# A change to a kernel

A Trainium2 kernel in raw Bass. Each change is traced through the code before it is run; then its result is given, and at the end why.

## The inputs

From the reference program:

~~~python
kernel_name = 'mk_cond_seq_d2_seqx_r8_66cf1c'
~~~

The reference program's inputs, by name, type and shape:

~~~text
x: float32 [32, 128, 128]
cond_256: float32 [32, 32]
fside_BxS_0: float32 [32, 128]
L0_cond_norm_w: float32 [128, 32]
L0_cond_up_w: float32 [1024, 128]
L0_cond_down_w: float32 [128, 512]
L1_cond_W_t1: float32 [128, 32]
L1_cond_b_t1: float32 [128]
L1_cond_W_t2: float32 [128, 128]
L1_cond_b_t2: float32 [128]
L1_cond_W_c: float32 [768, 128]
L1_cond_b_c: float32 [768]
L1_cond_W_qkv: float32 [384, 128]
L1_cond_b_qkv: float32 [384]
L1_cond_W_o: float32 [128, 128]
L1_cond_b_o: float32 [128]
L1_cond_W_f1: float32 [512, 128]
L1_cond_b_f1: float32 [512]
L1_cond_W_f2: float32 [128, 512]
L1_cond_b_f2: float32 [128]
~~~

## The kernel

This version passes the check below. Parts that the changes do not touch are left out, as marked.

~~~python
from contextlib import ExitStack
import numpy as np
import concourse.bass as bass
from concourse import mybir
F32 = mybir.dt.float32
BF16 = mybir.dt.bfloat16
ALU = mybir.AluOpType
ACT = mybir.ActivationFunctionType
X_AXIS = mybir.AxisListType.X
P = 128
B = 32
D = 128
C = 32
FF = 512
FC = FF // P
NH = 16
DH = D // NH
GRP = 4
GT = GRP * P
NG = B // GRP
NQ = 4
HQ = NH // NQ
VW = 32
Q_PART = [0, 0, 0, 1, 1, 2]
K_PART = [0, 1, 2, 0, 1, 0]
K_MAX = DH * len(Q_PART)
K_EXP = K_MAX + 3
BF16_ONES = float(np.array([0x3F803F80], np.uint32).view(np.float32)[0])
ROUND = 1.5 * 2.0 ** 23
EARLY = dict(up=2 * FF, down=FF, eye=P, scale_fside=B, b_t1=1, b_t2=1, t2=D)
LATE = dict(cw=6 * D, b_c=6, wq=D, wk=D, wv=D, wo=D, f1=FF, f2=FF, b_q=1, b_k=1, b_v=1, b_o=1,
            b_f1=FC, b_f2=1)
def columns(widths):
    at, out = 0, {}
    for name, w in widths.items():
        out[name] = (at, at + w)
        at += w
    return out, at
EARLY_AT, EARLY_W = columns(EARLY)
LATE_AT, LATE_W = columns(LATE)
class Count:
    def __init__(self, eng, i, width):
        self.eng, self.i, self.width, self.kept = eng, i, width, {}
        self.static = isinstance(i, int)
    def at(self, c, times=1, plus=0, now=False):
        by, add = self.width * times, c * times + plus
        if self.static:
            return by * self.i + add
        if (by, add) not in self.kept:
            self.kept[by, add] = self.eng.snap(self.i * by + add)
            if now:
                self.eng.to_reg(self.kept[by, add])
        return self.kept[by, add]
    def per(self, width):
        other = Count(self.eng, self.i, width)
        other.kept = self.kept
        return other
    def live(self, c, total):
        return not self.static or 0 <= self.width * self.i + c < total
def passes(eng, width, first, last, total, body):
    for i in range(first):
        body(Count(eng, i, width))
    with eng.Fori(first, last) as i:
        body(Count(eng, i, width))
    for i in range(last, total):
        body(Count(eng, i, width))
def build(nc, x, early, late, cond, out):
    x_d = x.rearrange("b t d -> t b d")
    out_d = out.rearrange("b t d -> t b d")
    with ExitStack() as ctx:
        def sb(name, shape, dt=F32):
            return ctx.enter_context(nc.sbuf_tensor(name, shape, dt))
        def sem(name):
            return ctx.enter_context(nc.semaphore(name))
        def sems(name, n):
            return [sem(f"{name}{k}") for k in range(n)]
        x_tok = sb("x_tok", [P, B * D])
        w_early = sb("w_early", [P, EARLY_W])
        w_late = sb("w_late", [P, LATE_W])
        w_cond = sb("w_cond", [C, B + D + D])
        def we(name):
            a, b = EARLY_AT[name]
            return w_early[:, a:b]
        def wl(name):
            a, b = LATE_AT[name]
            return w_late[:, a:b]
        eye = we("eye")
        eye_b = sb("eye_b", [P, P], BF16)
        ones = sb("ones", [P, P])
        scale0 = sb("scale0", [D, B])
        t1 = sb("t1", [D, B])
        t2 = sb("t2", [D, B])
        c_act = sb("c_act", [D, B])
        mods = sb("mods", [D, 6, B])
        w_abs = sb("w_abs", [P, 1])
        w_step = sb("w_step", [P, 1])
# ... lines 97 to 99 left out
        w_tern = sb("w_tern", [P, FF], BF16)
        w_ternT = sb("w_ternT", [P, FC, D], BF16)
        ssq = sb("ssq", [P, B])
        ms = sb("ms", [P, B])
        half = sb("half", [P, B])
        rstd0 = sb("rstd0", [P, B])
# ... lines 106 to 127 left out
        q_f = sb("q_f", [D, GT])
        k_f = sb("k_f", [D, GT])
        q_rest = sb("q_rest", [D, GT])
        k_rest = sb("k_rest", [D, GT])
        q_part = sb("q_part", [D, 3, GT], BF16)
        k_part = sb("k_part", [D, 3, GT], BF16)
        q_st = [sb(f"q_st{n}", [64, NH, GT], BF16) for n in range(2)]
        k_st = [sb(f"k_st{n}", [64, NH, GT], BF16) for n in range(2)]
        v_aug = sb("v_aug", [P, 2, GRP, NH, VW])
# ... lines 137 to 144 left out
        oT = sb("oT", [D, B * P])
# ... lines 146 to 149 left out
        psum = ctx.enter_context(nc.psum_tensor("psum", [P, 8, 512], F32))
        def bank(n):
            return psum[:, n, :]
        x_loaded, early_loaded, late_loaded, cond_loaded = sem("x_loaded"), sem("early_loaded"), sem("late_loaded"), sem("cond_loaded")
        const_set, half_set, eye_b_set, kv_const_set = sem("const_set"), sem("half_set"), sem("eye_b_set"), sem("kv_const_set")
        scale0_mm, scale0_set, t1_mm, t1_set, t2_mm, t2_set, c_set, mods_mm, mods_set = (
            sem(n) for n in ("scale0_mm", "scale0_set", "t1_mm", "t1_set", "t2_mm", "t2_set", "c_set", "mods_mm", "mods_set"))
        wabs_set, wabs_mm, wstep_set, winv_set, wrnd_set, wint_set, wtern_set, wternT_mm, wternT_set = (
            sem(n) for n in ("wabs_set", "wabs_mm", "wstep_set", "winv_set", "wrnd_set", "wint_set", "wtern_set", "wternT_mm", "wternT_set"))
        ssq_act, ssq_dve, ms_set, rstd0_set = sem("ssq_act"), sem("ssq_dve"), sem("ms_set"), sem("rstd0_set")
        a_xn, a_xT, a_h0T, a_gate_mm, a_val_mm, a_gate, a_hid, a_amax, a_qstep, a_qscale, a_ystep, a_hrnd, a_hint, a_hintT_mm, a_hintT, a_y_mm, a_x1, a_stats, a_mv, a_ln, a_lnT, a_h1T = (
            sem("a_" + n) for n in ("xn", "xT", "h0T", "gate_mm", "val_mm", "gate", "hid", "amax", "qstep", "qscale", "ystep", "hrnd", "hint", "hintT_mm", "hintT", "y_mm", "x1", "stats", "mv", "ln", "lnT", "h1T"))
        g_var, g_mean, g_rstd, g_shift, g_h1T, g_q_mm, g_k_mm, g_v_mm, g_q, g_k, g_q0, g_k0, g_v, g_split = (
            sem("g_" + n) for n in ("var", "mean", "rstd", "shift", "h1T", "q_mm", "k_mm", "v_mm", "q", "k", "q0", "k0", "v", "split"))
# ... lines 164 to 170 left out
        block = ctx.enter_context(nc.Block())
        def mm(o, w, m, start=True, stop=True):
            return nc.tensor.matmul(o, w, m, start=start, stop=stop)
        def tile_cols(t, off, n=1):
            return t[:, off:off + n * D] if isinstance(off, int) else t[:, bass.ds(off, n * D)]
        def col(t, c):
            return t[:, c:c + 1] if isinstance(c, int) else t[:, bass.ds(c, 1)]
        @block.sync
        def _(sp):
            sp.dma_start(w_cond[:, :], cond).then_inc(cond_loaded, 16)
            for g in range(0, NG, 2):
                sp.dma_start(x_tok[:, g * GT:(g + 2) * GT], x_d[:, g * GRP:(g + 2) * GRP, :]).then_inc(x_loaded, 16)
            sp.dma_start(w_late[:, :], late).then_inc(late_loaded, 16)
            def stack_q(g, rows):
                for r in rows:
                    sp.dma_start(q_st[g % 2][DH * r:DH * r + DH, :, :], q_part[:, Q_PART[r], :]).then_inc(q_stacked, 16)
            def stack_k(g, rows):
                for r in rows:
                    sp.dma_start(k_st[g % 2][DH * r:DH * r + DH, :, :], k_part[:, K_PART[r], :]).then_inc(k_stacked, 16)
            def attention(t):
                two = t.per(2)
                for j in range(8):
                    b = j - 8
                    g = (j + 1) // 4 - 1
                    stacks = two.live(g, NG)
                    def send_max():
                        if t.live(b + 1, B):
                            n = (b + 1) % 8
                            transposed = t.at(b + 2, now=True)
                            sp.wait_ge(b_mT, transposed)
                            sp.dma_start(q_st[n // 4][K_MAX:K_EXP, :, (n % 4) * P:(n % 4 + 1) * P],
                                         m_T[:, n % 2, :]).then_inc(m_stacked, 16)
                    if j % 4 == 3:
                        send_max()
                        if stacks:
                            ready, exps_done = two.at(g + 1, now=True), t.at(b + 1, now=True)
                            sp.wait_ge(g_q0, ready)
                            if two.live(g - 2, NG):
                                sp.wait_ge(b_s2[3], exps_done)
                            stack_q(g, [0, 1, 2])
                    elif j % 4 == 0:
                        if stacks:
                            ready = two.at(g + 1, now=True)
                            sp.wait_ge(g_q_split, ready)
                            stack_q(g, [3])
                        send_max()
                        if stacks:
                            stack_q(g, [4, 5])
                            sp.wait_ge(g_k0, ready)
                            stack_k(g, [0, 3, 5])
                    elif j % 4 == 1:
                        if stacks:
                            ready = two.at(g + 1, now=True)
                            sp.wait_ge(g_k_split, ready)
                            stack_k(g, [1])
                        send_max()
                        if stacks:
                            stack_k(g, [4, 2])
                    else:
                        send_max()
            sp.wait_ge(kv_const_set, 4)
            passes(sp, 8, 2, 4, 5, attention)
            def store(t):
                if t.live(-3, NG):
                    g = t.at(-3, GRP, now=True)
                    sp.wait_ge(c_out, t.at(-2))
                    dst = out_d[:, g:g + GRP, :] if t.static else out_d[:, bass.ds(g, GRP), :]
                    sp.dma_start(dst, out_t[:, :, :]).then_inc(stored, 16)
            passes(sp, 1, 4, 8, NG + 3, store)
            sp.wait_ge(stored, 16 * NG)
        @block.tensor
        def _(pe):
            pe.wait_ge(cond_loaded, 16)
            mm(bank(0)[:, 0:B], w_cond[:, B:B + D], w_cond[:, 0:B]).then_inc(scale0_mm, 1)
            mm(bank(1)[:, 0:B], w_cond[:, B + D:B + 2 * D], w_cond[:, 0:B]).then_inc(t1_mm, 1)
            pe.wait_ge(const_set, 1)
            pe.wait_ge(wabs_set, 1)
            mm(bank(2)[:, 0:1], ones[:, :], w_abs[:, :]).then_inc(wabs_mm, 1)
            pe.wait_ge(t1_set, 1)
            mm(bank(3)[:, 0:B], we("t2"), t1[:, :]).then_inc(t2_mm, 1)
            pe.wait_ge(wtern_set, 1)
            pe.wait_ge(eye_b_set, 1)
            for f in range(FC):
                last = nc.tensor.transpose(bank(4).bitcast(BF16)[:, f * P:(f + 1) * P], w_tern[:, f * P:(f + 1) * P], eye_b[:, :])
            last.then_inc(wternT_mm, 1)
            pe.wait_ge(c_set, 1)
            pe.wait_ge(late_loaded, 16)
            for n in range(6):
                last = mm(bank(5)[:, n * B:(n + 1) * B], wl("cw")[:, n * D:(n + 1) * D], c_act[:, :])
            last.then_inc(mods_mm, 1)
            pe.wait_ge(mods_set, 6)
            pe.wait_ge(wternT_set, 1)
            pe.wait_ge(scale0_set, 1)
            def gated_mlp(t):
                for j in range(4):
                    if t.live(j - 1, B):
                        pe.wait_ge(a_xn, t.at(j))
                        if t.live(j - 2, B):
                            pe.wait_ge(a_h0T, t.at(j - 1))
                        nc.tensor.transpose(bank(0)[:, 0:P], xn0[:, (j - 1) % 2, :], eye).then_inc(a_xT, 1)
                    if t.live(j - 2, B):
                        n = j % 2
                        pe.wait_ge(a_h0T, t.at(j - 1))
                        if t.live(j - 4, B):
                            pe.wait_ge(a_gate, t.at(j - 3))
                        mm(bank(1 + n), h0T[:, n, :], we("up")[:, FF:2 * FF]).then_inc(a_gate_mm, 1)
                    if t.live(j - 12, B):
                        pe.wait_ge(a_ln, t.at(j - 11))
                        if t.live(j - 13, B):
                            pe.wait_ge(a_h1T, t.at(j - 12))
                        nc.tensor.transpose(bank(7)[:, 0:P], xn_tile[:, j % 2, :], eye).then_inc(a_lnT, 1)
                    if t.live(j - 4, B):
                        n = j % 2
                        pe.wait_ge(a_hint, t.at(j - 3))
                        if t.live(j - 5, B):
                            pe.wait_ge(a_hintT, t.at(j - 4))
                        for f in range(FC):
                            last = nc.tensor.transpose(bank(5).bitcast(BF16)[:, f * P:(f + 1) * P],
                                                       hint[:, n, f * P:(f + 1) * P], eye_b[:, :])
                        last.then_inc(a_hintT_mm, 1)
                    if t.live(j - 2, B):
                        n = j % 2
                        if t.live(j - 4, B):
                            pe.wait_ge(a_hid, t.at(j - 3))
                        mm(bank(3 + n), h0T[:, n, :], we("up")[:, 0:FF]).then_inc(a_val_mm, 1)
                    if t.live(j - 5, B):
                        n = (j - 5) % 2
                        pe.wait_ge(a_hintT, t.at(j - 4))
                        if t.live(j - 6, B):
                            pe.wait_ge(a_x1, t.at(j - 5))
                        for f in range(FC):
                            last = mm(bank(6)[:, 0:D], hintT[:, n, f, :], w_ternT[:, f, :], f == 0, f == FC - 1)
                        last.then_inc(a_y_mm, 1)
                    if t.static and t.i == 9 and j == 0:
                        pe.wait_ge(g_h1T, 1)
                        pe.wait_ge(a_gate, B)
                        mm(bank(1), wl("wq"), h1T[:, :, :]).then_inc(g_q_mm, 1)
                        mm(bank(2), wl("wk"), h1T[:, :, :]).then_inc(g_k_mm, 1)
            passes(pe, 4, 3, 8, 11, gated_mlp)
            pe.wait_ge(a_h1T, B)
            pe.wait_ge(g_k, 1)
            def scores(c, q, sem_, k_rows, base):
                qs, ks, t0 = q_st[c // 4], k_st[c // 4], (c % 4) * P
# ... lines 314 to 361 left out
                    def to_features(c):
                        pe.wait_ge(b_otok, t.at(c + 1))
                        nc.tensor.transpose(bank(7)[:, 0:P], o_tok[:, :, :, :].rearrange("p a b c -> p (a b c)"), eye).then_inc(b_oT_mm, 1)
# ... lines 365 to 369 left out
                    def wait_for_max():
                        if t.live(b + 1, B):
                            pe.wait_ge(b_m, t.at(b + 2))
# ... lines 373 to 484 left out
            passes(pe, 1, 4, 8, NG + 3, mlp)
        @block.scalar
        def _(act):
            act.dma_start(w_early[:, :], early).then_inc(early_loaded, 16)
            act.wait_ge(t1_mm, 1)
            act.wait_ge(early_loaded, 16)
            nc.scalar.activation(t1[:, :], bank(1)[:, 0:B], ACT.Silu, bias=we("b_t1")).then_inc(t1_set, 1)
            act.wait_ge(t2_set, 1)
            nc.scalar.activation(c_act[:, :], t2[:, :], ACT.Silu).then_inc(c_set, 1)
            act.wait_ge(x_loaded, 16 * (NG // 2))
            with act.Fori(0, B // 2) as i:
                nc.scalar.activation(tile_cols(oT, i * D), tile_cols(x_tok, i * D), ACT.Square,
                                     accum_out=col(ssq, i)).then_inc(ssq_act, 1)
            def gated_mlp(t):
                for j in range(4):
                    if t.live(j - 2, B):
                        n = j % 2
                        act.wait_ge(a_gate_mm, t.at(j - 1))
                        if t.live(j - 4, B):
                            act.wait_ge(a_hid, t.at(j - 3))
                        nc.scalar.activation(gate[:, n, :], bank(1 + n), ACT.Gelu).then_inc(a_gate, 1)
                    if t.live(j - 1, B):
                        act.wait_ge(a_xT, t.at(j))
                        if t.live(j - 3, B):
                            act.wait_ge(a_val_mm, t.at(j - 2))
                        nc.scalar.activation(h0T[:, (j - 1) % 2, :], bank(0)[:, 0:P], ACT.Copy,
                                             scale=col(scale0, t.at(j - 1))).then_inc(a_h0T, 1)
                    if t.live(j - 11, B):
                        m = (j - 11) % 4
                        if m == 0:
                            act.wait_ge(g_shift, t.per(1).at(-1))
                        if t.live(j - 13, B):
                            act.wait_ge(a_lnT, t.at(j - 12))
                        nc.scalar.activation(xn_tile[:, (j - 11) % 2, :], tile_cols(x_tok, t.at(j - 11, D)), ACT.Identity,
                                             scale=rstd[:, m:m + 1], bias=shift[:, m:m + 1]).then_inc(a_ln, 1)
                    if t.live(j - 3, B):
                        n, m = (j - 3) % 2, (j - 3) % 4
                        act.wait_ge(a_qscale, t.at(j - 2))
                        if t.live(j - 5, B):
                            act.wait_ge(a_hint, t.at(j - 4))
                        nc.scalar.activation(hrnd[:, n, :], hid[:, n, :], ACT.Copy, bias=ROUND,
                                             scale=qscale[:, m:m + 1]).then_inc(a_hrnd, 1)
                    if t.live(j - 12, B):
                        act.wait_ge(a_lnT, t.at(j - 11))
                        nc.scalar.activation(tile_cols(oT, t.at(j - 12, P)), bank(7)[:, 0:P], ACT.Identity,
                                             bias=col(mods[:, 1, :], t.at(j - 12)), scale=col(mods[:, 0, :], t.at(j - 12))).then_inc(a_h1T, 1)
                    if t.static and t.i == 9 and j == 0:
                        act.wait_ge(late_loaded, 16)
                        act.wait_ge(g_q_mm, 1)
                        nc.scalar.activation(q_f[:, :], bank(1), ACT.Identity, bias=wl("b_q")).then_inc(g_q, 1)
                        act.wait_ge(g_k_mm, 1)
                        nc.scalar.activation(k_f[:, :], bank(2), ACT.Identity, bias=wl("b_k")).then_inc(g_k, 1)
            act.wait_ge(mods_set, 6)
            act.wait_ge(scale0_set, 1)
            passes(act, 4, 3, 8, 11, gated_mlp)
            def attention(t):
                two = t.per(2)
                for j in range(8):
# ... lines 543 to 570 left out
                    if j % 4 == 3 and two.live(g, NG) and not first_group:
                        act.wait_ge(g_k_mm, two.at(g + 1))
                        if two.live(g - 1, NG):
                            act.wait_ge(g_k_split, two.at(g))
                        nc.scalar.activation(k_f[:, :], bank(6), ACT.Identity, bias=wl("b_k")).then_inc(g_k, 1)
                    if j % 4 == 0 and two.live(g - 1, NG):
                        act.wait_ge(g_v_mm, two.at(g))
                        if t.static and t.i == 0:
                            act.wait_ge(kv_const_set, 4)
                        nc.scalar.copy(v_aug[:, (g - 1) % 2, :, :, 0:DH].rearrange("p s h d -> p (s h) d"),
                                       bank(6).rearrange("p (sh d) -> p sh d", d=DH)).then_inc(g_v, 1)
                    if on:
                        exps(3)
# ... lines 584 to 594 left out
            def mlp(t):
                if t.live(-2, NG):
                    for f in range(FC):
# ... lines 598 to 600 left out
                        nc.scalar.activation(g_act[:, f, :], bank(2 + f % 2), ACT.Gelu_apprx_tanh,
                                             bias=wl("b_f1")[:, f:f + 1]).then_inc(c_gelu[f], 1)
            passes(act, 1, 4, 8, NG + 3, mlp)
        @block.vector
        def _(dve):
            v = nc.vector
            v.memset(ones[:, :], 1.0).then_inc(const_set, 1)
            v.memset(half[:, :], -0.5).then_inc(half_set, 1)
            v.memset(round_c[:, :], ROUND).then_inc(half_set, 1)
            v.memset(zero_c[:, :], 0.0).then_inc(half_set, 1)
            v.memset(eps_c[:, :], 1e-5).then_inc(half_set, 1)
            dve.wait_ge(early_loaded, 16)
            v.tensor_copy(eye_b[:, :], eye).then_inc(eye_b_set, 1)
            v.tensor_reduce(w_abs[:, :], we("down"), X_AXIS, ALU.add, apply_absolute_value=True).then_inc(wabs_set, 1)
            dve.wait_ge(scale0_mm, 1)
            v.tensor_scalar(scale0[:, :], bank(0)[:, 0:B], 1.0, None, ALU.add).then_inc(scale0_set, 1)
            dve.wait_ge(wabs_mm, 1)
            v.tensor_scalar(w_step[:, :], bank(2)[:, 0:1], 1.0 / (D * FF), 1e-5, ALU.mult, ALU.max).then_inc(wstep_set, 1)
            dve.wait_ge(wstep_set, 1)
            v.reciprocal(w_inv[:, :], w_step[:, :]).then_inc(winv_set, 1)
            dve.wait_ge(winv_set, 1)
            v.tensor_scalar(w_rnd[:, :], we("down"), w_inv[:, :], ROUND, ALU.mult, ALU.add).then_inc(wrnd_set, 1)
            dve.wait_ge(wrnd_set, 1)
            v.tensor_scalar(w_int[:, :], w_rnd[:, :], -ROUND, 1.0, ALU.add, ALU.min).then_inc(wint_set, 1)
            dve.wait_ge(wint_set, 1)
            v.tensor_scalar(w_tern[:, :], w_int[:, :], -1.0, None, ALU.max).then_inc(wtern_set, 1)
            dve.wait_ge(t2_mm, 1)
            v.scalar_tensor_tensor(t2[:, :], bank(3)[:, 0:B], we("b_t2"), we("scale_fside"), ALU.add, ALU.add).then_inc(t2_set, 1)
            dve.wait_ge(wternT_mm, 1)
            v.tensor_copy(w_ternT[:, :, :].rearrange("p a b -> p (a b)"), bank(4).bitcast(BF16)[:, 0:FF]).then_inc(wternT_set, 1)
            dve.wait_ge(x_loaded, 16 * (NG // 2))
            for b in range(B // 2, B):
                v.tensor_tensor_reduce(tile_cols(oT, b * D), tile_cols(x_tok, b * D), tile_cols(x_tok, b * D), 1.0, 0.0,
                                       ALU.mult, ALU.add, col(ssq, b)).then_inc(ssq_dve, 1)
            dve.wait_ge(ssq_dve, B // 2)
            dve.wait_ge(ssq_act, B // 2)
            v.tensor_scalar(ms[:, :], ssq[:, :], 1.0 / D, 1e-6, ALU.mult, ALU.add).then_inc(ms_set, 1)
            dve.wait_ge(mods_mm, 1)
            dve.wait_ge(late_loaded, 16)
            for n in range(6):
                v.tensor_scalar(mods[:, n, :], bank(5)[:, n * B:(n + 1) * B], wl("b_c")[:, n:n + 1], None, ALU.add).then_inc(mods_set, 1)
            def first_part(ready, full, part, split, stacked, done, t, g):
                dve.wait_ge(ready, t.at(g + 1))
                if t.live(g - 1, NG):
                    dve.wait_ge(split, t.at(g))
                    dve.wait_ge(stacked, t.at(g, 16 * 6))
                v.tensor_copy(part[:, 0, :], full[:, :]).then_inc(done, 1)
            def gated_mlp(t):
                for j in range(4):
                    if t.live(j - 4, B):
                        n = j % 2
                        dve.wait_ge(a_hintT_mm, t.at(j - 3))
                        if t.live(j - 6, B):
                            dve.wait_ge(a_y_mm, t.at(j - 5))
                            dve.wait_ge(a_x1, t.at(j - 5))
                        v.tensor_copy(hintT[:, n, :, :].rearrange("p a b -> p (a b)"), bank(5).bitcast(BF16)[:, 0:FF]).then_inc(a_hintT, 1)
                    elif t.live(j - 6, B):
                        dve.wait_ge(a_x1, t.at(j - 5))
                    if t.live(j - 6, B):
                        v.bn_stats(stats[:, j % 2, :], tile_cols(x_tok, t.at(j - 6, D))).then_inc(a_stats, 1)
                    if t.live(j - 2, B):
                        n, m = j % 2, (j - 2) % 4
# ... lines 663 to 675 left out
                    if t.live(j - 2, B):
# ... lines 677 to 684 left out
                        v.reciprocal(qscale[:, m:m + 1], qstep[:, m:m + 1]).then_inc(a_qscale, 1)
                        v.tensor_scalar(ystep[:, m:m + 1], qstep[:, m:m + 1], w_step[:, :], None, ALU.mult).then_inc(a_ystep, 1)
                    elif t.live(j - 6, B):
                        dve.wait_ge(a_stats, t.at(j - 5))
                        if j == 2:
                            dve.wait_ge(g_mean, t.per(1).at(-1))
                    if t.live(j - 6, B):
                        m = (j - 6) % 4
                        v.bn_aggr(mv[:, m, :], stats[:, j % 2, :]).then_inc(a_mv, 1)
                    if t.static and t.i == 9 and j == 0:
                        first_part(g_q, q_f, q_part, None, None, g_q0, t.per(1), -9)
                        first_part(g_k, k_f, k_part, None, None, g_k0, t.per(1), -9)
            passes(dve, 4, 3, 8, 11, gated_mlp)
            def attention(t):
                two = t.per(2)
# ... lines 700 to 784 left out
        def _(pool):
            p = nc.gpsimd
            for n in range(2):
                p.memset(k_st[n][32:64, :, :].rearrange("p h t -> p (h t)").bitcast(F32), BF16_ONES).then_inc(kv_const_set, 1)
                pool.wait_ge(kv_const_set, n + 1)
            p.memset(v_aug[:, :, :, :, :].rearrange("p n s h c -> p (n s h c)"), 0.0).then_inc(kv_const_set, 1)
            pool.wait_ge(kv_const_set, 3)
            p.memset(v_aug[:, :, :, :, DH:DH + 1].rearrange("p n s h c -> p (n s h) c"), 1.0).then_inc(kv_const_set, 1)
            pool.wait_ge(half_set, 4)
            pool.wait_ge(ms_set, 1)
            p.tensor_tensor(rstd0[:, :], ms[:, :], half[:, :], ALU.pow).then_inc(rstd0_set, 1)
            pool.wait_ge(rstd0_set, 1)
            def other_parts(t, g):
                for full, part, rest, ready, done in ((q_f, q_part, q_rest, g_q0, g_q_split), (k_f, k_part, k_rest, g_k0, g_k_split)):
                    pool.wait_ge(ready, t.at(g + 1))
                    p.tensor_tensor(rest[:, :], full[:, :], part[:, 0, :], ALU.subtract).then_inc(g_split, 1)
                    k = 4 if full is k_f else 2
                    pool.wait_ge(g_split, t.at(g, 4, k - 1))
                    p.tensor_tensor(part[:, 1, :], rest[:, :], zero_c[:, :].to_broadcast([P, GT]), ALU.add).then_inc(g_split, 1)
                    pool.wait_ge(g_split, t.at(g, 4, k))
                    p.tensor_tensor(part[:, 2, :], rest[:, :], part[:, 1, :], ALU.subtract).then_inc(done, 1)
            def group_h1T(off):
                p.tensor_tensor(h1T[:, :, :].rearrange("p s t -> p (s t)"), tile_cols(oT, off, GRP),
                                zero_c[:, :].to_broadcast([P, GT]), ALU.add).then_inc(g_h1T, 1)
            def gated_mlp(t):
                for j in range(4):
                    ln, one = j == 2 and t.live(-8, B), t.per(1)
                    if ln:
                        if t.live(-12, B):
                            pool.wait_ge(g_shift, one.at(-2))
                        pool.wait_ge(a_mv, t.at(-4))
                        p.tensor_tensor(var_e[:, :], mv[:, :, 1], eps_c[:, :].to_broadcast([P, GRP]), ALU.add).then_inc(g_var, 1)
                        p.tensor_tensor(neg_mean[:, :], zero_c[:, :].to_broadcast([P, GRP]), mv[:, :, 0], ALU.subtract).then_inc(g_mean, 1)
                    if t.live(j, B):
                        if t.live(j - 2, B):
                            pool.wait_ge(a_xT, t.at(j - 1))
                        p.tensor_tensor(xn0[:, j % 2, :], tile_cols(x_tok, t.at(j, D)),
                                        col(rstd0, t.at(j)).to_broadcast([P, D]), ALU.mult).then_inc(a_xn, 1)
                    if t.live(j - 3, B):
                        n = (j - 3) % 2
                        pool.wait_ge(a_hrnd, t.at(j - 2))
                        if t.live(j - 5, B):
                            pool.wait_ge(a_hintT_mm, t.at(j - 4))
                        p.tensor_tensor(hint[:, n, :], hrnd[:, n, :], round_c[:, :].to_broadcast([P, FF]), ALU.subtract).then_inc(a_hint, 1)
                    if ln:
                        if t.live(-12, B):
                            pool.wait_ge(a_ln, t.at(-8))
                        pool.wait_ge(g_var, one.at(-1))
                        p.tensor_tensor(rstd[:, :], var_e[:, :], half[:, 0:GRP], ALU.pow).then_inc(g_rstd, 1)
                        pool.wait_ge(g_mean, one.at(-1))
                        pool.wait_ge(g_rstd, one.at(-1))
                        p.tensor_tensor(shift[:, :], neg_mean[:, :], rstd[:, :], ALU.mult).then_inc(g_shift, 1)
                    if t.static and t.i == 8 and j == 3:
                        pool.wait_ge(a_h1T, GRP)
                        group_h1T(0)
                    if t.static and t.i == 9 and j == 0:
                        other_parts(one, -9)
            passes(pool, 4, 3, 8, 11, gated_mlp)
            def normalize(t, off, mv_set, var_set, rstd_set, xc_set, xn_set, n):
                p.tensor_tensor(var_e[:, :], mv[:, :, 1], eps_c[:, :].to_broadcast([P, GRP]), ALU.add).then_inc(var_set, 1)
                p.tensor_tensor(xc[:, :, :], tile_cols(x_tok, off, GRP).rearrange("p (s d) -> p s d", s=GRP),
                                mv[:, :, 0].unsqueeze(2).to_broadcast([P, GRP, D]), ALU.subtract).then_inc(xc_set, 1)
                pool.wait_ge(var_set, n)
                p.tensor_tensor(rstd[:, :], var_e[:, :], half[:, 0:GRP], ALU.pow).then_inc(rstd_set, 1)
                pool.wait_ge(rstd_set, n)
                pool.wait_ge(xc_set, n)
                p.tensor_tensor(xn[:, :, :], xc[:, :, :], rstd[:, :].unsqueeze(2).to_broadcast([P, GRP, D]), ALU.mult).then_inc(xn_set, 1)
            def attention(t):
                two = t.per(2)
                for j in range(8):
                    g = j // 4
                    if two.live(g, NG) and not (t.static and t.i == 0 and g == 0):
                        if j % 4 == 1:
                            pool.wait_ge(g_v_mm, two.at(g))
                            pool.wait_ge(a_h1T, two.at(g, 4, 4))
                            group_h1T(two.at(g, GT))
                        if j % 4 == 3:
                            other_parts(two, g)
# ... lines 863 to 870 left out
def kernel(**inputs):
# ... lines 872 to 874 left out
    W = lambda n: a["L1_cond_" + n]
    by_dim = lambda m: m.reshape(NH, DH, -1).transpose(1, 0, 2).reshape(D, -1)
    cols = lambda v, n=1: v.reshape(n, P).T
    wq, wk, wv = W("W_qkv").reshape(3, D, D)
    bq, bk, bv = W("b_qkv").reshape(3, D)
    f2 = W("W_f2").T.reshape(FC, P, D).transpose(1, 0, 2).reshape(P, FF)
    early = np.concatenate([a["L0_cond_up_w"].T, a["L0_cond_down_w"], np.eye(P, dtype=np.float32), a["fside_BxS_0"].T,
                            cols(W("b_t1")), cols(W("b_t2")), W("W_t2").T], axis=1)
    late = np.concatenate([W("W_c").T, cols(W("b_c"), 6), by_dim(wq).T, by_dim(wk).T, wv.T, W("W_o").T, W("W_f1").T, f2,
                           by_dim(bq), by_dim(bk), cols(bv), cols(W("b_o")), cols(W("b_f1"), FC), cols(W("b_f2"))], axis=1)
    cond = np.concatenate([a["cond_256"].T, a["L0_cond_norm_w"].T, W("W_t1").T], axis=1)
    arrays = {"x": a["x"], "early": early, "late": late, "cond": cond}
    arrays = {k: np.ascontiguousarray(v) for k, v in arrays.items()}
    nc = bacc.Bacc("TRN2", target_bir_lowering=False, num_devices=1)
    args = [nc.dram_tensor(n, v.shape, mybir.dt.from_np(v.dtype), kind="ExternalInput").ap() for n, v in arrays.items()]
    out = nc.dram_tensor("out", (B, P, D), F32, kind="ExternalOutput").ap()
# ... lines 891 to 894 left out
~~~

## The check

Each version is built for the chip and then run in the instruction-level simulator with its race detector on. The run must end, and the outputs must be finite and agree with the reference within bounds. A version can fail by a data race, a semaphore race, a deadlock, NaN or inf, wrong values, a read of memory that it has not written, or a refusal by the build. The simulator fills memory that was never written with NaN and refuses most reads of bytes that still belong to an earlier tile.

## Change 1, to the kernel above

~~~diff
--- before.py
+++ after.py
@@ -27,7 +27,8 @@
 K_EXP = K_MAX + 3
 BF16_ONES = float(np.array([0x3F803F80], np.uint32).view(np.float32)[0])
 ROUND = 1.5 * 2.0 ** 23
-EARLY = dict(up=2 * FF, down=FF, eye=P, scale_fside=B, b_t1=1, b_t2=1, t2=D)
+FIRST = dict(eye=P, t2=D, scale_fside=B, b_t1=1, b_t2=1)
+EARLY = dict(up=2 * FF, down=FF)
 LATE = dict(cw=6 * D, b_c=6, wq=D, wk=D, wv=D, wo=D, f1=FF, f2=FF, b_q=1, b_k=1, b_v=1, b_o=1,
             b_f1=FC, b_f2=1)
 def columns(widths):
@@ -36,6 +37,7 @@
         out[name] = (at, at + w)
         at += w
     return out, at
+FIRST_AT, FIRST_W = columns(FIRST)
 EARLY_AT, EARLY_W = columns(EARLY)
 LATE_AT, LATE_W = columns(LATE)
 class Count:
@@ -64,7 +66,7 @@
         body(Count(eng, i, width))
     for i in range(last, total):
         body(Count(eng, i, width))
-def build(nc, x, early, late, cond, out):
+def build(nc, x, first, early, late, cond, out):
     x_d = x.rearrange("b t d -> t b d")
     out_d = out.rearrange("b t d -> t b d")
     with ExitStack() as ctx:
@@ -75,16 +77,20 @@
         def sems(name, n):
             return [sem(f"{name}{k}") for k in range(n)]
         x_tok = sb("x_tok", [P, B * D])
+        w_first = sb("w_first", [P, FIRST_W])
         w_early = sb("w_early", [P, EARLY_W])
         w_late = sb("w_late", [P, LATE_W])
         w_cond = sb("w_cond", [C, B + D + D])
         def we(name):
             a, b = EARLY_AT[name]
             return w_early[:, a:b]
+        def wf(name):
+            a, b = FIRST_AT[name]
+            return w_first[:, a:b]
         def wl(name):
             a, b = LATE_AT[name]
             return w_late[:, a:b]
-        eye = we("eye")
+        eye = wf("eye")
         eye_b = sb("eye_b", [P, P], BF16)
         ones = sb("ones", [P, P])
         scale0 = sb("scale0", [D, B])
@@ -150,8 +156,10 @@
         psum = ctx.enter_context(nc.psum_tensor("psum", [P, 8, 512], F32))
         def bank(n):
             return psum[:, n, :]
-        x_loaded, early_loaded, late_loaded, cond_loaded = sem("x_loaded"), sem("early_loaded"), sem("late_loaded"), sem("cond_loaded")
-        const_set, half_set, eye_b_set, kv_const_set = sem("const_set"), sem("half_set"), sem("eye_b_set"), sem("kv_const_set")
+        x_loaded = sems("x_loaded", NG // 2)
+        first_loaded, early_loaded, late_loaded, cond_loaded = sem("first_loaded"), sem("early_loaded"), sem("late_loaded"), sem("cond_loaded")
+        const_set, half_set, eye_b_set, k_const_set, v_const_set = (
+            sem(n) for n in ("const_set", "half_set", "eye_b_set", "k_const_set", "v_const_set"))
         scale0_mm, scale0_set, t1_mm, t1_set, t2_mm, t2_set, c_set, mods_mm, mods_set = (
             sem(n) for n in ("scale0_mm", "scale0_set", "t1_mm", "t1_set", "t2_mm", "t2_set", "c_set", "mods_mm", "mods_set"))
         wabs_set, wabs_mm, wstep_set, winv_set, wrnd_set, wint_set, wtern_set, wternT_mm, wternT_set = (
@@ -179,7 +187,7 @@
         def _(sp):
             sp.dma_start(w_cond[:, :], cond).then_inc(cond_loaded, 16)
             for g in range(0, NG, 2):
-                sp.dma_start(x_tok[:, g * GT:(g + 2) * GT], x_d[:, g * GRP:(g + 2) * GRP, :]).then_inc(x_loaded, 16)
+                sp.dma_start(x_tok[:, g * GT:(g + 2) * GT], x_d[:, g * GRP:(g + 2) * GRP, :]).then_inc(x_loaded[g // 2], 16)
             sp.dma_start(w_late[:, :], late).then_inc(late_loaded, 16)
             def stack_q(g, rows):
                 for r in rows:
@@ -228,7 +236,7 @@
                             stack_k(g, [4, 2])
                     else:
                         send_max()
-            sp.wait_ge(kv_const_set, 4)
+            sp.wait_ge(k_const_set, 2)
             passes(sp, 8, 2, 4, 5, attention)
             def store(t):
                 if t.live(-3, NG):
@@ -243,26 +251,40 @@
             pe.wait_ge(cond_loaded, 16)
             mm(bank(0)[:, 0:B], w_cond[:, B:B + D], w_cond[:, 0:B]).then_inc(scale0_mm, 1)
             mm(bank(1)[:, 0:B], w_cond[:, B + D:B + 2 * D], w_cond[:, 0:B]).then_inc(t1_mm, 1)
-            pe.wait_ge(const_set, 1)
-            pe.wait_ge(wabs_set, 1)
-            mm(bank(2)[:, 0:1], ones[:, :], w_abs[:, :]).then_inc(wabs_mm, 1)
+            pe.wait_ge(first_loaded, 16)
             pe.wait_ge(t1_set, 1)
-            mm(bank(3)[:, 0:B], we("t2"), t1[:, :]).then_inc(t2_mm, 1)
-            pe.wait_ge(wtern_set, 1)
-            pe.wait_ge(eye_b_set, 1)
-            for f in range(FC):
-                last = nc.tensor.transpose(bank(4).bitcast(BF16)[:, f * P:(f + 1) * P], w_tern[:, f * P:(f + 1) * P], eye_b[:, :])
-            last.then_inc(wternT_mm, 1)
-            pe.wait_ge(c_set, 1)
-            pe.wait_ge(late_loaded, 16)
-            for n in range(6):
-                last = mm(bank(5)[:, n * B:(n + 1) * B], wl("cw")[:, n * D:(n + 1) * D], c_act[:, :])
-            last.then_inc(mods_mm, 1)
-            pe.wait_ge(mods_set, 6)
-            pe.wait_ge(wternT_set, 1)
+            mm(bank(3)[:, 0:B], wf("t2"), t1[:, :]).then_inc(t2_mm, 1)
             pe.wait_ge(scale0_set, 1)
+            pe.wait_ge(t2_set, 1)
+            def quantize_down_sum():
+                pe.wait_ge(const_set, 1)
+                pe.wait_ge(wabs_set, 1)
+                mm(bank(7)[:, 0:1], ones[:, :], w_abs[:, :]).then_inc(wabs_mm, 1)
+            def transpose_down():
+                pe.wait_ge(wtern_set, 1)
+                pe.wait_ge(eye_b_set, 1)
+                for f in range(FC):
+                    last = nc.tensor.transpose(bank(5).bitcast(BF16)[:, f * P:(f + 1) * P], w_tern[:, f * P:(f + 1) * P], eye_b[:, :])
+                last.then_inc(wternT_mm, 1)
+            def modulations():
+                pe.wait_ge(wternT_set, 1)
+                pe.wait_ge(wstep_set, 1)
+                pe.wait_ge(c_set, 1)
+                pe.wait_ge(late_loaded, 16)
+                for n in range(6):
+                    last = mm(bank(7)[:, n * B:(n + 1) * B], wl("cw")[:, n * D:(n + 1) * D], c_act[:, :])
+                last.then_inc(mods_mm, 1)
             def gated_mlp(t):
                 for j in range(4):
+                    if t.static and t.i == 0 and j == 2:
+                        quantize_down_sum()
+                    if t.static and t.i == 1 and j == 0:
+                        transpose_down()
+                        modulations()
+                    if t.static and t.i == 2 and j == 3:
+                        pe.wait_ge(mods_set, 6)
+                    if t.static and t.i == 0 and j == 2:
+                        pe.wait_ge(early_loaded, 16)
                     if t.live(j - 1, B):
                         pe.wait_ge(a_xn, t.at(j))
                         if t.live(j - 2, B):
@@ -301,7 +323,7 @@
                         for f in range(FC):
                             last = mm(bank(6)[:, 0:D], hintT[:, n, f, :], w_ternT[:, f, :], f == 0, f == FC - 1)
                         last.then_inc(a_y_mm, 1)
-                    if t.static and t.i == 9 and j == 0:
+                    if t.static and t.i == 8 and j == 2:
                         pe.wait_ge(g_h1T, 1)
                         pe.wait_ge(a_gate, B)
                         mm(bank(1), wl("wq"), h1T[:, :, :]).then_inc(g_q_mm, 1)
@@ -485,16 +507,20 @@
             passes(pe, 1, 4, 8, NG + 3, mlp)
         @block.scalar
         def _(act):
+            act.dma_start(w_first[:, :], first).then_inc(first_loaded, 16)
             act.dma_start(w_early[:, :], early).then_inc(early_loaded, 16)
             act.wait_ge(t1_mm, 1)
-            act.wait_ge(early_loaded, 16)
-            nc.scalar.activation(t1[:, :], bank(1)[:, 0:B], ACT.Silu, bias=we("b_t1")).then_inc(t1_set, 1)
+            act.wait_ge(first_loaded, 16)
+            nc.scalar.activation(t1[:, :], bank(1)[:, 0:B], ACT.Silu, bias=wf("b_t1")).then_inc(t1_set, 1)
             act.wait_ge(t2_set, 1)
             nc.scalar.activation(c_act[:, :], t2[:, :], ACT.Silu).then_inc(c_set, 1)
-            act.wait_ge(x_loaded, 16 * (NG // 2))
-            with act.Fori(0, B // 2) as i:
-                nc.scalar.activation(tile_cols(oT, i * D), tile_cols(x_tok, i * D), ACT.Square,
-                                     accum_out=col(ssq, i)).then_inc(ssq_act, 1)
+            def squares(tiles):
+                for b in tiles:
+                    if b % (2 * GRP) in (0, GRP):
+                        act.wait_ge(x_loaded[b // (2 * GRP)], 16)
+                    nc.scalar.activation(tile_cols(oT, b * D), tile_cols(x_tok, b * D), ACT.Square,
+                                         accum_out=col(ssq, b)).then_inc(ssq_act, 1)
+            squares(range(GRP, 2 * GRP))
             def gated_mlp(t):
                 for j in range(4):
                     if t.live(j - 2, B):
@@ -528,13 +554,17 @@
                         act.wait_ge(a_lnT, t.at(j - 11))
                         nc.scalar.activation(tile_cols(oT, t.at(j - 12, P)), bank(7)[:, 0:P], ACT.Identity,
                                              bias=col(mods[:, 1, :], t.at(j - 12)), scale=col(mods[:, 0, :], t.at(j - 12))).then_inc(a_h1T, 1)
-                    if t.static and t.i == 9 and j == 0:
+                    if t.static and t.i < 2:
+                        b = 2 * GRP + 3 * (4 * t.i + j)
+                        squares(range(b, b + 3))
+                    if t.static and t.i == 2 and j == 3:
+                        act.wait_ge(mods_set, 6)
+                    if t.static and t.i == 8 and j == 2:
                         act.wait_ge(late_loaded, 16)
                         act.wait_ge(g_q_mm, 1)
                         nc.scalar.activation(q_f[:, :], bank(1), ACT.Identity, bias=wl("b_q")).then_inc(g_q, 1)
                         act.wait_ge(g_k_mm, 1)
                         nc.scalar.activation(k_f[:, :], bank(2), ACT.Identity, bias=wl("b_k")).then_inc(g_k, 1)
-            act.wait_ge(mods_set, 6)
             act.wait_ge(scale0_set, 1)
             passes(act, 4, 3, 8, 11, gated_mlp)
             def attention(t):
@@ -576,7 +606,7 @@
                     if j % 4 == 0 and two.live(g - 1, NG):
                         act.wait_ge(g_v_mm, two.at(g))
                         if t.static and t.i == 0:
-                            act.wait_ge(kv_const_set, 4)
+                            act.wait_ge(v_const_set, 2)
                         nc.scalar.copy(v_aug[:, (g - 1) % 2, :, :, 0:DH].rearrange("p s h d -> p (s h) d"),
                                        bank(6).rearrange("p (sh d) -> p sh d", d=DH)).then_inc(g_v, 1)
                     if on:
@@ -609,13 +639,29 @@
             v.memset(round_c[:, :], ROUND).then_inc(half_set, 1)
             v.memset(zero_c[:, :], 0.0).then_inc(half_set, 1)
             v.memset(eps_c[:, :], 1e-5).then_inc(half_set, 1)
-            dve.wait_ge(early_loaded, 16)
-            v.tensor_copy(eye_b[:, :], eye).then_inc(eye_b_set, 1)
-            v.tensor_reduce(w_abs[:, :], we("down"), X_AXIS, ALU.add, apply_absolute_value=True).then_inc(wabs_set, 1)
+            v.memset(v_aug[:, :, :, :, :].rearrange("p n s h c -> p (n s h c)"), 0.0).then_inc(v_const_set, 1)
+            dve.wait_ge(v_const_set, 1)
+            v.memset(v_aug[:, :, :, :, DH:DH + 1].rearrange("p n s h c -> p (n s h) c"), 1.0).then_inc(v_const_set, 1)
             dve.wait_ge(scale0_mm, 1)
             v.tensor_scalar(scale0[:, :], bank(0)[:, 0:B], 1.0, None, ALU.add).then_inc(scale0_set, 1)
+            dve.wait_ge(first_loaded, 16)
+            v.tensor_copy(eye_b[:, :], eye).then_inc(eye_b_set, 1)
+            dve.wait_ge(t2_mm, 1)
+            v.scalar_tensor_tensor(t2[:, :], bank(3)[:, 0:B], wf("b_t2"), wf("scale_fside"), ALU.add, ALU.add).then_inc(t2_set, 1)
+            dve.wait_ge(x_loaded[0], 16)
+            for b in range(GRP):
+                v.tensor_tensor_reduce(tile_cols(oT, b * D), tile_cols(x_tok, b * D), tile_cols(x_tok, b * D), 1.0, 0.0,
+                                       ALU.mult, ALU.add, col(ssq, b)).then_inc(ssq_dve, 1)
+            dve.wait_ge(ssq_dve, GRP)
+            def mean_squares(first, last):
+                v.tensor_scalar(ms[:, first:last], ssq[:, first:last], 1.0 / D, 1e-6, ALU.mult, ALU.add).then_inc(ms_set, 1)
+            mean_squares(0, GRP)
+            dve.wait_ge(ssq_act, GRP)
+            mean_squares(GRP, 2 * GRP)
+            dve.wait_ge(early_loaded, 16)
+            v.tensor_reduce(w_abs[:, :], we("down"), X_AXIS, ALU.add, apply_absolute_value=True).then_inc(wabs_set, 1)
             dve.wait_ge(wabs_mm, 1)
-            v.tensor_scalar(w_step[:, :], bank(2)[:, 0:1], 1.0 / (D * FF), 1e-5, ALU.mult, ALU.max).then_inc(wstep_set, 1)
+            v.tensor_scalar(w_step[:, :], bank(7)[:, 0:1], 1.0 / (D * FF), 1e-5, ALU.mult, ALU.max).then_inc(wstep_set, 1)
             dve.wait_ge(wstep_set, 1)
             v.reciprocal(w_inv[:, :], w_step[:, :]).then_inc(winv_set, 1)
             dve.wait_ge(winv_set, 1)
@@ -624,21 +670,6 @@
             v.tensor_scalar(w_int[:, :], w_rnd[:, :], -ROUND, 1.0, ALU.add, ALU.min).then_inc(wint_set, 1)
             dve.wait_ge(wint_set, 1)
             v.tensor_scalar(w_tern[:, :], w_int[:, :], -1.0, None, ALU.max).then_inc(wtern_set, 1)
-            dve.wait_ge(t2_mm, 1)
-            v.scalar_tensor_tensor(t2[:, :], bank(3)[:, 0:B], we("b_t2"), we("scale_fside"), ALU.add, ALU.add).then_inc(t2_set, 1)
-            dve.wait_ge(wternT_mm, 1)
-            v.tensor_copy(w_ternT[:, :, :].rearrange("p a b -> p (a b)"), bank(4).bitcast(BF16)[:, 0:FF]).then_inc(wternT_set, 1)
-            dve.wait_ge(x_loaded, 16 * (NG // 2))
-            for b in range(B // 2, B):
-                v.tensor_tensor_reduce(tile_cols(oT, b * D), tile_cols(x_tok, b * D), tile_cols(x_tok, b * D), 1.0, 0.0,
-                                       ALU.mult, ALU.add, col(ssq, b)).then_inc(ssq_dve, 1)
-            dve.wait_ge(ssq_dve, B // 2)
-            dve.wait_ge(ssq_act, B // 2)
-            v.tensor_scalar(ms[:, :], ssq[:, :], 1.0 / D, 1e-6, ALU.mult, ALU.add).then_inc(ms_set, 1)
-            dve.wait_ge(mods_mm, 1)
-            dve.wait_ge(late_loaded, 16)
-            for n in range(6):
-                v.tensor_scalar(mods[:, n, :], bank(5)[:, n * B:(n + 1) * B], wl("b_c")[:, n:n + 1], None, ALU.add).then_inc(mods_set, 1)
             def first_part(ready, full, part, split, stacked, done, t, g):
                 dve.wait_ge(ready, t.at(g + 1))
                 if t.live(g - 1, NG):
@@ -691,9 +722,21 @@
                     if t.live(j - 6, B):
                         m = (j - 6) % 4
                         v.bn_aggr(mv[:, m, :], stats[:, j % 2, :]).then_inc(a_mv, 1)
-                    if t.static and t.i == 9 and j == 0:
-                        first_part(g_q, q_f, q_part, None, None, g_q0, t.per(1), -9)
-                        first_part(g_k, k_f, k_part, None, None, g_k0, t.per(1), -9)
+                    if t.static and t.i == 1 and j == 0:
+                        dve.wait_ge(ssq_act, 4 * GRP)
+                        mean_squares(2 * GRP, 5 * GRP)
+                        dve.wait_ge(wternT_mm, 1)
+                        v.tensor_copy(w_ternT[:, :, :].rearrange("p a b -> p (a b)"), bank(5).bitcast(BF16)[:, 0:FF]).then_inc(wternT_set, 1)
+                        dve.wait_ge(mods_mm, 1)
+                        dve.wait_ge(late_loaded, 16)
+                        for n in range(6):
+                            v.tensor_scalar(mods[:, n, :], bank(7)[:, n * B:(n + 1) * B], wl("b_c")[:, n:n + 1], None, ALU.add).then_inc(mods_set, 1)
+                    if t.static and t.i == 2 and j == 0:
+                        dve.wait_ge(ssq_act, 7 * GRP)
+                        mean_squares(5 * GRP, 8 * GRP)
+                    if t.static and t.i == 8 and j == 3:
+                        first_part(g_q, q_f, q_part, None, None, g_q0, t.per(1), -8)
+                        first_part(g_k, k_f, k_part, None, None, g_k0, t.per(1), -8)
             passes(dve, 4, 3, 8, 11, gated_mlp)
             def attention(t):
                 two = t.per(2)
@@ -785,15 +828,13 @@
         def _(pool):
             p = nc.gpsimd
             for n in range(2):
-                p.memset(k_st[n][32:64, :, :].rearrange("p h t -> p (h t)").bitcast(F32), BF16_ONES).then_inc(kv_const_set, 1)
-                pool.wait_ge(kv_const_set, n + 1)
-            p.memset(v_aug[:, :, :, :, :].rearrange("p n s h c -> p (n s h c)"), 0.0).then_inc(kv_const_set, 1)
-            pool.wait_ge(kv_const_set, 3)
-            p.memset(v_aug[:, :, :, :, DH:DH + 1].rearrange("p n s h c -> p (n s h) c"), 1.0).then_inc(kv_const_set, 1)
+                p.memset(k_st[n][32:64, :, :].rearrange("p h t -> p (h t)").bitcast(F32), BF16_ONES).then_inc(k_const_set, 1)
+                pool.wait_ge(k_const_set, n + 1)
             pool.wait_ge(half_set, 4)
-            pool.wait_ge(ms_set, 1)
-            p.tensor_tensor(rstd0[:, :], ms[:, :], half[:, :], ALU.pow).then_inc(rstd0_set, 1)
-            pool.wait_ge(rstd0_set, 1)
+            def rms(g, ms_ready):
+                pool.wait_ge(ms_set, ms_ready)
+                p.tensor_tensor(rstd0[:, g * GRP:(g + 1) * GRP], ms[:, g * GRP:(g + 1) * GRP], half[:, 0:GRP], ALU.pow).then_inc(rstd0_set, 1)
+            rms(0, 1)
             def other_parts(t, g):
                 for full, part, rest, ready, done in ((q_f, q_part, q_rest, g_q0, g_q_split), (k_f, k_part, k_rest, g_k0, g_k_split)):
                     pool.wait_ge(ready, t.at(g + 1))
@@ -815,6 +856,8 @@
                         pool.wait_ge(a_mv, t.at(-4))
                         p.tensor_tensor(var_e[:, :], mv[:, :, 1], eps_c[:, :].to_broadcast([P, GRP]), ALU.add).then_inc(g_var, 1)
                         p.tensor_tensor(neg_mean[:, :], zero_c[:, :].to_broadcast([P, GRP]), mv[:, :, 0], ALU.subtract).then_inc(g_mean, 1)
+                    if t.static and t.i < 3 and j == 0:
+                        pool.wait_ge(rstd0_set, t.i + 1)
                     if t.live(j, B):
                         if t.live(j - 2, B):
                             pool.wait_ge(a_xT, t.at(j - 1))
@@ -834,11 +877,17 @@
                         pool.wait_ge(g_mean, one.at(-1))
                         pool.wait_ge(g_rstd, one.at(-1))
                         p.tensor_tensor(shift[:, :], neg_mean[:, :], rstd[:, :], ALU.mult).then_inc(g_shift, 1)
-                    if t.static and t.i == 8 and j == 3:
+                    if t.static:
+                        for g, ms_ready in {(0, 1): [(1, 2)], (1, 1): [(2, 3)], (1, 2): [(3, 3)], (1, 3): [(4, 3)],
+                                            (2, 1): [(5, 4)], (2, 3): [(6, 4), (7, 4)]}.get((t.i, j), []):
+                            rms(g, ms_ready)
+                        if t.i == 2 and j == 3:
+                            pool.wait_ge(rstd0_set, NG)
+                    if t.static and t.i == 8 and j == 0:
                         pool.wait_ge(a_h1T, GRP)
                         group_h1T(0)
-                    if t.static and t.i == 9 and j == 0:
-                        other_parts(one, -9)
+                    if t.static and t.i == 8 and j == 3:
+                        other_parts(one, -8)
             passes(pool, 4, 3, 8, 11, gated_mlp)
             def normalize(t, off, mv_set, var_set, rstd_set, xc_set, xn_set, n):
                 p.tensor_tensor(var_e[:, :], mv[:, :, 1], eps_c[:, :].to_broadcast([P, GRP]), ALU.add).then_inc(var_set, 1)
@@ -878,12 +927,12 @@
     wq, wk, wv = W("W_qkv").reshape(3, D, D)
     bq, bk, bv = W("b_qkv").reshape(3, D)
     f2 = W("W_f2").T.reshape(FC, P, D).transpose(1, 0, 2).reshape(P, FF)
-    early = np.concatenate([a["L0_cond_up_w"].T, a["L0_cond_down_w"], np.eye(P, dtype=np.float32), a["fside_BxS_0"].T,
-                            cols(W("b_t1")), cols(W("b_t2")), W("W_t2").T], axis=1)
+    first = np.concatenate([np.eye(P, dtype=np.float32), W("W_t2").T, a["fside_BxS_0"].T, cols(W("b_t1")), cols(W("b_t2"))], axis=1)
+    early = np.concatenate([a["L0_cond_up_w"].T, a["L0_cond_down_w"]], axis=1)
     late = np.concatenate([W("W_c").T, cols(W("b_c"), 6), by_dim(wq).T, by_dim(wk).T, wv.T, W("W_o").T, W("W_f1").T, f2,
                            by_dim(bq), by_dim(bk), cols(bv), cols(W("b_o")), cols(W("b_f1"), FC), cols(W("b_f2"))], axis=1)
     cond = np.concatenate([a["cond_256"].T, a["L0_cond_norm_w"].T, W("W_t1").T], axis=1)
-    arrays = {"x": a["x"], "early": early, "late": late, "cond": cond}
+    arrays = {"x": a["x"], "first": first, "early": early, "late": late, "cond": cond}
     arrays = {k: np.ascontiguousarray(v) for k, v in arrays.items()}
     nc = bacc.Bacc("TRN2", target_bir_lowering=False, num_devices=1)
     args = [nc.dram_tensor(n, v.shape, mybir.dt.from_np(v.dtype), kind="ExternalInput").ap() for n, v in arrays.items()]
~~~

### Trace

1. Hunks in order.
- `FIRST`/`EARLY`: `eye`, `t2`, `scale_fside`, `b_t1`, `b_t2` move from `w_early` to a new SBUF tensor `w_first`, read through `wf`. The host builds a matching `first` array.
- Semaphores: `x_loaded` becomes four, `first_loaded` is new, and `kv_const_set` splits into `k_const_set` and `v_const_set`.
- SP: each x load increments its own semaphore, and the wait becomes `k_const_set >= 2`.
- PE: the preamble shrinks. `quantize_down_sum` (bank 7) goes to i=0 j=2. `transpose_down` (bank 5) and `modulations` (bank 7) go to the top of i=1 j=0. `mods_set` is waited on at i=2 j=3. The first q/k projections move to i=8 j=2.
- ACT: `w_first` gets its own DMA. Squares of tiles 4..7 come before the loop, and three tiles per step follow for i=0,1. The `mods_set` wait moves to i=2 j=3.
- DVE: the `v_aug` memsets arrive, as do squares of tiles 0..3 and pieces of `ms`. The `w_ternT` copy and `mods` move to the end of i=1 j=0, and `first_part` to i=8 j=3.
- Pool: `v_aug` memsets go, `rstd0` is made per group by `rms`, and `group_h1T(0)` and `other_parts` move earlier.

2. Columns of `first`: eye 0..127, t2 128..255, scale_fside 256..287, b_t1 288, b_t2 289. The host concatenation has the same order. `early` is up 1024 then down 512, also matching. SBUF growth is nil apart from the split. Every `wf` read has a `first_loaded` wait on its engine (PE, ACT, DVE). PE first reads `we("up")` at i=0 j=2, directly after `pe.wait_ge(early_loaded, 16)`. This closes.

3. Could tiles be read before their x load? ACT waits at b=4 on `x_loaded[0]`, then at b=8, 12, 16, 20, 24 and 28 on the proper entry. DVE waits on `x_loaded[0]` before tiles 0..3. Pool's tiles 0..7 follow `ms_set` 1 and 2, both issued behind that DVE wait. Each load has its own semaphore, which agrees with the Trainium skill on DMA: the full 16 means all data landed, with one semaphore per transfer in flight. Closes.

4. Square counts. Before the loop ACT makes 4 (tiles 4..7). At i=0, j=0..3 it makes 8..10, 11..13, 14..16 and 17..19, for a total of 16. DVE's `ssq_act >= 4 * GRP` is 16 and covers columns 8..19, which is `mean_squares(8, 20)`. At i=1 it makes 20..31, for a total of 28 = `7 * GRP`. Closes.

5. PSUM reuse in the preamble. Bank 0 is reused after `scale0_set`, bank 3 after `t2_set`, and bank 1 after `t1_set`. Bank 7 holds the weight sum, and `modulations` waits on `wstep_set` before overwriting it. The first LN transpose into bank 7 is at i=3, after `mods_set` 6 is waited on at i=2 j=3. Closes.

6. Does i=0 run through? Pool's `rms(0, 1)` needs `ms_set` 1, which DVE gives early. Pool makes xn0 tile 0. PE j=1 transposes it, and ACT copies it to `h0T`. At j=2 PE waits for `wabs_set`. DVE has issued that after `early_loaded`, needing only `ssq_act` 4 from ACT's preamble squares. PE then gives `wabs_mm`, and DVE goes on to `w_tern` and enters its loop. ACT's preamble Silu needs `t2_set`, which DVE makes before its wait for ACT's squares. No cycle is found here. Part of DVE's quantization lines is left out.

7. Bank 5 at i=1 j=0 has two users on PE: the ternary transposes and the first hint transposes. Are they ordered with DVE's two copies without a circle? PE's order at i=1 j=0 is:
- `transpose_down()`: waits `wtern_set` 1 and `eye_b_set` 1, both met, and increments `wternT_mm`.
- `modulations()`: first line `pe.wait_ge(wternT_set, 1)`.
- Only later in the same body, `if t.live(j - 4, B)`: 4*1+0-4 = 0, live, so hint tile 0 is transposed with `last.then_inc(a_hintT_mm, 1)`.

8. DVE's order at i=1 j=0 is:
- The first statement of the body is `if t.live(j - 4, B)`: 0, live.
- `dve.wait_ge(a_hintT_mm, t.at(j - 3))`: 4*1+0-3 = 1.
- The new block stands after `bn_aggr`, at the end of the body: `dve.wait_ge(wternT_mm, 1)`, then the `tensor_copy` to `w_ternT` with `.then_inc(wternT_set, 1)`.

So DVE needs `a_hintT_mm` = 1 before it can issue the copy that gives `wternT_set`.

9. Can `a_hintT_mm` reach 1 earlier? At i=0 the PE condition is j-4 < 0 for every j, so no hint transpose is issued there. The only increment of it is the one in PE's loop, and its first is at i=1 j=0, behind `modulations`. Can `wternT_set` come from elsewhere? The DVE preamble copy from bank 4 is removed, and the moved copy is its only printed increment. The left-out DVE lines sit in parts that the change does not touch. In the version before, the preamble held the increment.

10. Does the structure of the queues save it? Each engine has its own instruction stream and synchronizes through semaphores, as the Trainium skill's architecture overview states. A wait holds the instructions behind it. PE's hint transposes stand behind the `wternT_set` wait, and DVE's ternary copy stands behind the `a_hintT_mm` wait. Neither wait can be met, on any schedule. PE stops with `wternT_mm` = 1 and `wternT_set` = 0, and DVE stops with `a_hintT_mm` = 0.

11. Remaining places, briefly. Pool's `rms` calls at (1,1) need `ms_set` 3, which sits in DVE's stuck block, so Pool stops too. ACT soon stops for lack of `a_gate_mm`. At i=8, `a_gate >= 32` is met by tile 31 at ACT's j=1, before PE's j=2 use. `first_part` at -8 gives `t.at(-7)` = 1 for i=8, as -9 did for i=9. The `v_aug` memsets are ordered by `v_const_set` 1. Pool's `rstd0_set` is waited on as i+1, which matches groups 0 and 1 at i=0 and i=1.

12. Weighing. No race or unwritten read was found on the path before i=1 j=0. The circle between PE's `wternT_set` wait and DVE's `a_hintT_mm` wait is closed by printed lines and is certain. The forecast is that the run stops there with every engine waiting.

Verdict before the run: it deadlocks (chance of passing: 3 in 100).

### Result

The version deadlocked.

~~~text
DeadlockException: Deadlock detected!
simulate(): machine quiescent with 8 timeline(s) still parked — deadlock:
  Core 0: PE waits for DVE, DVE waits for PE.
  The program has branches, so an instruction said to be still to come may never run.
  Core 0: PE is stuck at I-300 (EventSemaphore, just before kernel.py:181): wternT_set (Sem130) is 0 and must be >= 1. DVE I-3680 (TensorCopy, kernel.py:729) would add 1, but comes 8 instructions after I-3665, where DVE is stuck.
  Core 0: DVE is stuck at I-3665 (TensorCopy, kernel.py:687): a_hintT_mm (Sem148) is 0 and must be >= 1. PE I-318 (Matmult, kernel.py:310) would add 1, but comes 15 instructions after I-300, where PE is stuck; 15 more instructions would add to it.
  Core 0: PL is stuck at I-4935 (TensorTensor, kernel.py:871): a_hrnd (Sem146) is 1 and must be >= 2. ACT I-2755 (Activation, kernel.py:551) would add 1, but comes 4 instructions after I-2749, where ACT is stuck; 14 more instructions would add to it.
  Core 0: ACT is stuck at I-2749 (EventSemaphore, just before kernel.py:531): a_gate_mm (Sem138) is 2 and must be >= 3. PE I-313 (Matmult, kernel.py:181) would add 1, but comes 11 instructions after I-300, where PE is stuck; 13 more instructions would add to it.
  Core 0: SP is stuck at I-60 (DMACopy, kernel.py:194): g_q0 (Sem167) is 0 and must be >= 1. DVE I-4040 (TensorCopy, kernel.py:678) would add 1, but comes 212 instructions after I-3665, where DVE is stuck; 5 more instructions would add to it.
~~~

## Trying a fix

Steps 7 to 10 found this fault: PE at I-300 awaits `wternT_set`, while DVE at I-3665 awaits `a_hintT_mm`, with the copy I-3680 behind it. DVE must empty bank 5's ternary transposes first, so the copy belongs above the hint copy in that same body.

~~~diff
--- before.py
+++ after.py
@@ -679,4 +679,7 @@
             def gated_mlp(t):
                 for j in range(4):
+                    if t.static and t.i == 1 and j == 0:
+                        dve.wait_ge(wternT_mm, 1)
+                        v.tensor_copy(w_ternT[:, :, :].rearrange("p a b -> p (a b)"), bank(5).bitcast(BF16)[:, 0:FF]).then_inc(wternT_set, 1)
                     if t.live(j - 4, B):
                         n = j % 2
@@ -726,6 +729,4 @@
                         dve.wait_ge(ssq_act, 4 * GRP)
                         mean_squares(2 * GRP, 5 * GRP)
-                        dve.wait_ge(wternT_mm, 1)
-                        v.tensor_copy(w_ternT[:, :, :].rearrange("p a b -> p (a b)"), bank(5).bitcast(BF16)[:, 0:FF]).then_inc(wternT_set, 1)
                         dve.wait_ge(mods_mm, 1)
                         dve.wait_ge(late_loaded, 16)
~~~

`transpose_down` needs only preamble results, so DVE's copy can now run and release PE through `modulations` to the hint transposes, which still overwrite bank 5 only after `wternT_set`. The `mods` and `ms` work stays at the end of the body, where its producers no longer wait for DVE. Counts are unchanged. The remaining risk is a race or wait further on that the stop hid, above all in the earlier projections at i=8 or in left-out lines. Chance of passing: 86 in 100.

The patched version passed the check.

The run confirms that DVE's copy ahead of the hint wait clears the deadlock and that nothing later fails this check; it was not run on a chip. The patch cures the fault and keeps the change's schedule otherwise. The forecast's "its producers no longer wait for DVE" is false: `modulations` still waits for DVE's `wternT_set` and `wstep_set`, whose increments come before DVE's `mods_mm` wait. The try's risk remark named left-out lines, but its patch rests on printed ones.

## Why change 1 failed

The deciding rule is that an engine's own stream holds later instructions behind a wait. The Trainium skill's architecture overview gives each engine its own stream, and its hang guide names unsatisfiable waits as a cause. Before the change the ternary transposes and the copy to `w_ternT` both stood in the preambles, ahead of every hint transpose and hint copy. A chip would hang too (not run).

The trace in hindsight. The verdict before the run was right. Steps 7 to 9 decided it: the PE and DVE orders, the threshold 1, and the check that neither semaphore has an earlier increment.

Step 11 is false in "Pool's `rms` calls at (1,1) need `ms_set` 3, which sits in DVE's stuck block, so Pool stops too". Pool never reaches (1,1). It stops at i=1, j=0 on `a_hrnd`, which is 1 and must be >= 2 (4·1+0−2 = 2), since ACT is held at `a_gate_mm` 2 of 3.

Step 2 is loose in "directly after": at i=0 j=2 the transpose of `xn0` stands between `pe.wait_ge(early_loaded, 16)` and the first read of `we("up")`. The wait still comes first.

The square counts 4, 16 and 28 recount correctly. The first run settles step 6: i=0 runs through, although some DVE loop lines were left out. The patched version passed, so the check found no second fault behind the deadlock.

To carry over. When a preamble handshake between two engines moves into a shared loop step, list each engine's waits and increments in that step in order, and check that neither increment stands behind a wait which only an instruction behind the other engine's wait for that increment could meet.
